# A change to a kernel

A Trainium2 kernel in raw Bass. Each change is traced through the code before it is run; then its result is given, and at the end why.

## The inputs

From the reference program:

~~~python
kernel_name = 'mk_rec_standalone_d1_rec_r8_2b2dd8'
_drawn_inputs = setup_inputs
def setup_inputs(seed: int=0):
    np.random.seed(seed)
    _w = jnp.asarray
    def _rec_inputs():
        import jax
        import jax.numpy as jnp
        _rk = jax.random.key(seed)
        r_features = jax.random.uniform(jax.random.fold_in(_rk, 1), (1024, 2, 5128), jnp.float32, 0.0, 1)
        r_stm = 0.00782532 + 1.00527 * jax.random.normal(jax.random.fold_in(_rk, 2), (1024, 2, 1), jnp.float32)
        return (r_features, r_stm)
    r_features, r_stm = _rec_inputs()
    def _L0_rec_setup():
        import jax, jax.numpy as jnp
        import numpy as np
        B, P, NUM_FEATURES, M = (512, 2, 5128, 512)
        key = jax.random.key(seed)
        ks = jax.random.split(key, 8)
        return {'features': jax.random.uniform(ks[0], (B, P, NUM_FEATURES), dtype=jnp.float32), 'stm': jax.random.normal(ks[1], (B, P, 1), dtype=jnp.float32), 'W_ft': jax.random.normal(ks[2], (M, NUM_FEATURES), dtype=jnp.float32) * 0.01, 'b_ft': jax.random.normal(ks[3], (M,), dtype=jnp.float32) * 0.01, 'W1': jax.random.normal(ks[4], (32, 2 * M), dtype=jnp.float32) * 0.05, 'b1': jax.random.normal(ks[5], (32,), dtype=jnp.float32) * 0.05, 'W2': jax.random.normal(ks[6], (1, 32), dtype=jnp.float32) * 0.1, 'b2': jax.random.normal(ks[7], (1,), dtype=jnp.float32) * 0.1}
    _L0_rec_all = _L0_rec_setup()
    _L0_rec_in = {k: v for k, v in _L0_rec_all.items() if k in ('W_ft', 'b_ft', 'W1', 'b1', 'W2', 'b2')}
    del _L0_rec_all
    return {'r_features': r_features, 'r_stm': r_stm, 'L0_rec_W_ft': _L0_rec_in['W_ft'], 'L0_rec_b_ft': _L0_rec_in['b_ft'], 'L0_rec_W1': _L0_rec_in['W1'], 'L0_rec_b1': _L0_rec_in['b1'], 'L0_rec_W2': _L0_rec_in['W2'], 'L0_rec_b2': _L0_rec_in['b2']}
def setup_inputs(seed=0):
    import zlib
    import numpy as np
    out = dict(_drawn_inputs(seed))
    spreads = {}
    factors = {'L0_rec_b_ft': 2.797}
    for name, (base, spread) in spreads.items():
        noise = np.random.default_rng([zlib.crc32(name.encode()), seed]).standard_normal(out[name].shape)
        drawn = base * np.exp(spread * noise) if base else spread * noise
        out[name] = jnp.asarray(drawn.astype(out[name].dtype))
    for name, factor in factors.items():
        out[name] = (out[name] * factor).astype(out[name].dtype)
    return out
~~~

## The kernel

This version passes the check below.

~~~python
from contextlib import ExitStack
import concourse.bass as bass
from concourse import mybir
F32 = mybir.dt.float32
F32R = mybir.dt.float32r
ALU = mybir.AluOpType
ACT = mybir.ActivationFunctionType
P = 128
BANK = 512
WARM_UP = 22
K_PAIRS = 20
COLS = 1024
MH = 256
PASSES = 3
STEPS = PASSES * K_PAIRS + K_PAIRS // 2
STAGED = 4
OPEN = 12
RAW = 6
RAW_HOME = 4
HI = 3
OPEN_HALVES = ((0, 0), (1, 0), (2, 0), (0, 1), (3, 0), (1, 1), (2, 1), (3, 1)) + tuple(
    (g, pos) for g in range(STAGED, OPEN) for pos in range(2))
TURN = 2 * K_PAIRS
LATE_S2 = STAGED
HALVES = (((0, 0, 0), (1, 1, 4)), ((1, 1, 0), (0, 0, 4)), ((1, 0, 0), (0, 1, 4)), ((0, 0, 0), (1, 1, 0)))
def pass_of(g):
    f = min(g // K_PAIRS, PASSES)
    return f, g - f * K_PAIRS
def feature_net(nc, x_p, w_p, x_rest, w_rest, stm, b_ft, w1_t, b1, w2_t, b2, out):
    L1 = w1_t.shape[2]
    Q = P // L1
    QB = BANK // Q
    M = 2 * MH
    UT = M // P
    PERSP = COLS // BANK
    KT1 = PERSP * UT
    R = 8
    ctx = ExitStack()
    with ctx:
        base = (nc.sbuf_base + 63) // 64 * 64
        place = [base]
        def sb(name, shape, dt=F32, at=None):
            nbytes = 4
            for n in shape[1:]:
                nbytes *= n
            offset = place[0] if at is None else at
            if at is None:
                place[0] += (nbytes + 63) // 64 * 64
            return nc.alloc_sbuf_tensor_at(name, shape, dt, offset=offset)
        def sem(name):
            return ctx.enter_context(nc.semaphore(name))
        CST = 2 * RAW_HOME
        TST = CST + 4
        KEPT = 2 * RAW
        OUT = TST + 8
        xs_at = place[0]
        xs = sb("xs", [P, TST + K_PAIRS, COLS])
        x_lo = [sb("x_lo_home", [P, CST, COLS], F32R, at=xs_at),
                sb("x_lo_early", [P, 4, COLS], F32R, at=xs_at + 4 * CST * COLS),
                sb("x_lo_late", [P, 4, COLS], F32R, at=xs_at + 4 * TST * COLS)]
        ws_at = place[0]
        ws = sb("ws", [P, KEPT + K_PAIRS, MH])
        w_lo = sb("w_lo", [P, RAW, 2, MH], F32R, at=ws_at)
        x_hi = sb("x_hi", [P, HI, 2, COLS], F32R)
        w_hi = sb("w_hi", [P, HI, 2, MH], F32R)
        c_at = place[0]
        c_early = sb("c_early", [P, 2, 2 * COLS])
        c_late = sb("c_late", [P, 2, 2 * COLS], at=xs_at + 4 * CST * COLS)
        c_all = [c_early[:, 0, :], c_early[:, 1, :], c_late[:, 0, :], c_late[:, 1, :]]
        open_x = sb("open_x", [P, STAGED, COLS], at=c_at)
        xr_raw = sb("xr_raw", [P, 2, COLS], at=c_at)
        wr_raw = sb("wr_raw", [P, 3, MH], at=c_at + 8 * COLS)
        xr_low = sb("xr_low", [P, 2, COLS], F32R, at=c_at)
        wr_low = sb("wr_low", [P, 3, MH], F32R, at=c_at + 8 * COLS)
        xr_at = place[0]
        xr = sb("xr", [P, 2, COLS], F32R)
        open_w = sb("open_w", [P, STAGED, MH], at=xr_at)
        wr = sb("wr", [P, 3, MH], F32R)
        stm_at = xs_at + 4 * (TST + 4) * COLS
        stm_all = sb("stm_all", [P, 2, COLS], at=stm_at)
        part = sb("part", [P, 2, BANK], at=stm_at + 8 * COLS)
        hid = sb("hid", [P, 2, QB], at=stm_at + 12 * COLS)
        res = sb("res", [Q, 2, QB], at=stm_at + 13 * COLS)
        b_ft_col = sb("b_ft_col", [P, UT])
        w1_sb = sb("w1_sb", [P, KT1, L1])
        b1_col = sb("b1_col", [P, 1])
        add_up = sb("add_up", [P, L1])
        w2_diag = sb("w2_diag", [P, Q])
        b2_col = sb("b2_col", [Q, 1])
        idle = sb("idle", [P, BANK // 2], mybir.dt.bfloat16)
        sums = ctx.enter_context(nc.psum_tensor("sums", [P, 8, BANK], F32))
        x_loaded = [sem(f"x_loaded{j}") for j in range(RAW)]
        w_loaded = [sem(f"w_loaded{j}") for j in range(RAW)]
        t_loaded = [sem(f"t_loaded{j}") for j in range(RAW)]
        s_loaded = [sem(f"s_loaded{j}") for j in range(RAW)]
        open_w_loaded = [sem(f"open_w_loaded{j}") for j in range(STAGED)]
        open_x_loaded = [sem(f"open_x_loaded{j}") for j in range(STAGED + 1)]
        open_hi = sem("open_hi")
        open_lo = sem("open_lo")
        a_done = sem("a_done")
        x_sum = sem("x_sum")
        w_sum = sem("w_sum")
        s_kept = sem("s_kept")
        x_hi_ready = sem("x_hi_ready")
        w_hi_ready = sem("w_hi_ready")
        x_lo_ready = sem("x_lo_ready")
        w_lo_ready = sem("w_lo_ready")
        step_done = sem("step_done")
        bank_full = sem("bank_full")
        drained = sem("drained")
        seeded = sem("seeded")
        idle_zeroed = sem("idle_zeroed")
        rest_loaded = sem("rest_loaded")
        rest_hi = sem("rest_hi")
        rest_signed = sem("rest_signed")
        rest_low = sem("rest_low")
        rest_ready = sem("rest_ready")
        const_zeroed = sem("const_zeroed")
        add_up_built = sem("add_up_built")
        b_loaded = sem("b_loaded")
        head_loaded = sem("head_loaded")
        stm_loaded = sem("stm_loaded")
        c_sum = sem("c_sum")
        act_ready = sem("act_ready")
        last_sum = sem("last_sum")
        l1_full = sem("l1_full")
        part_ready = sem("part_ready")
        l1_summed = sem("l1_summed")
        hid_ready = sem("hid_ready")
        l2_full = sem("l2_full")
        res_ready = sem("res_ready")
        stored = sem("stored")
        REST_DMAS = P // (2 * R) + Q
        HEAD_DMAS = 2 + 2 * Q
        def slot(g):
            return g % RAW if g < TURN else (g - TURN) % RAW
        def raw_x(g):
            n = slot(g)
            if n < RAW_HOME:
                return 2 * n
            return (CST if g < TURN else TST) + 2 * (n - RAW_HOME)
        def raw_w(g):
            return 2 * slot(g)
        def x_pair(g):
            f, k = pass_of(g)
            i = raw_x(g)
            j = TST + k if f < 2 else i + 1
            return xs[:, i:j + 1:j - i, :]
        def low_x(g):
            n = slot(g)
            if n < RAW_HOME:
                return x_lo[0][:, 2 * n:2 * n + 2, :]
            n = 2 * (n - RAW_HOME)
            return x_lo[1 if g < TURN else 2][:, n:n + 2, :]
        def w_pair(g):
            f, k = pass_of(g)
            i = raw_w(g)
            j = KEPT + k if f == 1 else i + 1
            return ws[:, i:j + 1:j - i, :]
        def loads_x(g):
            f, _ = pass_of(g)
            return 0 if g < STAGED else 2 if f == PASSES else 1
        def loads_w(g):
            f, _ = pass_of(g)
            return 2 if f == PASSES else 1
        def x_count(g):
            return 16 * sum(loads_x(i) for i in range(g + 1) if slot(i) == slot(g))
        def w_count(g):
            return 16 * sum(loads_w(i) for i in range(g + 1) if slot(i) == slot(g))
        def t_count(k):
            return 16 * (k // RAW + 1)
        def later(g):
            return g - OPEN + 1
        def pieces(g, pos):
            if (g, pos) == (0, 0) or (g < STAGED and pos == 1):
                return (0, BANK), (BANK, COLS)
            return ((0, COLS),)
        def halves_before(n):
            return sum(1 + len(pieces(*half)) for half in OPEN_HALVES[:n])
        def x_sums(g):
            return g + 1 + min(g + 1, STAGED)
        def kept_count(g):
            f, k = pass_of(g)
            if f == 0:
                return max(g + 1 - LATE_S2, 0)
            return K_PAIRS - LATE_S2 + k + 1 if f == 1 and k < LATE_S2 else K_PAIRS
        block = ctx.enter_context(nc.Block())
        @block.sync
        def _(sp):
            sp.dma_start(open_x[:, 0, 0:BANK], x_p[0, :, 0, 0:BANK]).then_inc(open_x_loaded[0], 16)
            sp.dma_start(open_x[:, 0, BANK:COLS], x_p[0, :, 0, BANK:COLS]).then_inc(open_x_loaded[STAGED], 16)
            for g, pos in OPEN_HALVES[1:2 * STAGED]:
                if pos == 0:
                    if g > 1:
                        sp.dma_start(open_w[:, g, :], w_p[g, :, 0, :]).then_inc(open_w_loaded[g], 16)
                    sp.dma_start(open_x[:, g, :], x_p[g, :, 0, :]).then_inc(open_x_loaded[g], 16)
                else:
                    sp.dma_start(ws[:, raw_w(g) + 1, :], w_p[g, :, 1, :]).then_inc(w_loaded[g], 16)
                    sp.dma_start(ws[:, KEPT + g, :], w_p[g, :, 2, :]).then_inc(s_loaded[g], 16)
                    sp.dma_start(xs[:, TST + g, :], x_p[g, :, 1, :]).then_inc(t_loaded[g], 16)
            for g in range(STAGED, STEPS):
                f, k = pass_of(g)
                if g in (TURN + RAW_HOME, TURN + RAW_HOME + 1):
                    sp.wait_ge(x_sum, x_sums(TURN + 2 * (g - TURN - RAW_HOME) + 1))
                elif TURN <= g < TURN + RAW_HOME:
                    sp.wait_ge(step_done, g - RAW_HOME + 1)
                elif g >= RAW:
                    sp.wait_ge(step_done, g - RAW + 1)
                i, j, n = raw_w(g), raw_x(g), slot(g)
                if f == 0:
                    sp.dma_start(ws[:, i:i + 2, :], w_p[k, :, 0:2, :]).then_inc(w_loaded[n], 16)
                    sp.dma_start(ws[:, KEPT + k, :], w_p[k, :, 2, :]).then_inc(s_loaded[n], 16)
                    sp.dma_start(xs[:, j, :], x_p[k, :, 0, :]).then_inc(x_loaded[n], 16)
                    sp.dma_start(xs[:, TST + k, :], x_p[k, :, 1, :]).then_inc(t_loaded[n], 16)
                elif f == 1:
                    sp.dma_start(ws[:, i:i + 2, :], w_p[k, :, 0:2, :]).then_inc(w_loaded[n], 16)
                    sp.dma_start(xs[:, j:j + 2, :], x_p[k, :, 1:3, :]).then_inc(x_loaded[n], 16)
                elif f == 2:
                    sp.dma_start(ws[:, i:i + 2, :], w_p[k, :, 2:4, :]).then_inc(w_loaded[n], 16)
                    sp.dma_start(xs[:, j:j + 2, :], x_p[k, :, 2:4, :]).then_inc(x_loaded[n], 16)
                else:
                    for pos in range(2):
                        sp.dma_start(ws[:, i + pos, :], w_p[2 * k + pos, :, 3, :]).then_inc(w_loaded[n], 16)
                        sp.dma_start(xs[:, j + pos, :], x_p[2 * k + pos, :, 3, :]).then_inc(x_loaded[n], 16)
                if g == TURN + 10:
                    sp.wait_ge(x_sum, x_sums(TURN + 5))
                    sp.dma_start(stm_all[:, :, :].rearrange("p h n -> p (h n)"),
                                 stm.rearrange("(a n) -> a n", a=1).broadcast_to([P, 2 * COLS]))\
                        .then_inc(stm_loaded, 16)
            for n, h in enumerate((1, 0)):
                sp.wait_ge(res_ready, n + 1)
                sp.dma_start(out.rearrange("(h q n) -> h q n", h=2, q=Q)[h], res[:, h, :]).then_inc(stored, 16)
            sp.wait_ge(stored, 32)
        @block.gpsimd
        def _(pool):
            pool.memset(add_up[:, :], 0.0).then_inc(add_up_built, 1)
            pool.memset(b1_col[:, :], 0.0).then_inc(const_zeroed, 1)
            pool.memset(w2_diag[:, :], 0.0).then_inc(const_zeroed, 1)
            for g in range(P // L1):
                pool.wait_ge(add_up_built, g + 1)
                pool.affine_select(out=add_up[:, :], in_=add_up[:, :], compare_op=ALU.not_equal, fill=1.0,
                                   base=-L1 * g, pattern=[[-1, L1]], channel_multiplier=1)\
                    .then_inc(add_up_built, 1)
            pool.wait_ge(step_done, 9)
            pool.dma_start(b_ft_col[:, :], b_ft).then_inc(b_loaded, 16)
            pool.dma_start(xr_raw[:, :, :], x_rest).then_inc(rest_loaded, 16)
            pool.dma_start(wr_raw[:, 0:2, :], w_rest).then_inc(rest_loaded, 16)
            pool.dma_start(w1_sb[:, :, :], w1_t).then_inc(head_loaded, 16)
            pool.wait_ge(const_zeroed, 2)
            pool.dma_start(b1_col[0:L1, :], b1).then_inc(head_loaded, 16)
            for q in range(Q):
                pool.dma_start(w2_diag[q * L1:(q + 1) * L1, q:q + 1], w2_t).then_inc(head_loaded, 16)
                pool.dma_start(b2_col[q:q + 1, :], b2).then_inc(head_loaded, 16)
            pool.wait_ge(rest_low, 1)
            for q in range(R, P, 2 * R):
                pool.dma_start(xr[q:q + R, :, :].bitcast(F32), xr_low[q:q + R, :, :].bitcast(F32))\
                    .then_inc(rest_ready, 16)
            pool.wait_ge(rest_low, 2)
            for q in range(2 * R, P, 4 * R):
                pool.dma_start(wr[q:q + 2 * R, :, :].bitcast(F32), wr_low[q:q + 2 * R, :, :].bitcast(F32))\
                    .then_inc(rest_ready, 16)
        @block.scalar
        def _(sc):
            def open_half(n, g, pos):
                if g >= HI:
                    sc.wait_ge(step_done if pos else a_done, g - HI + 1)
                if pos == 0 and g < STAGED:
                    sc.wait_ge(open_w_loaded[g], 16)
                    nc.scalar.activation(w_hi[:, g % HI, 0, :], open_w[:, g, :], ACT.Copy).then_inc(open_hi, 1)
                    sc.wait_ge(open_x_loaded[g], 16)
                    for i, (a, b) in enumerate(pieces(g, 0)):
                        if i:
                            sc.wait_ge(open_x_loaded[STAGED], 16)
                        nc.scalar.activation(x_hi[:, g % HI, 0, a:b], open_x[:, g, a:b], ACT.Copy).then_inc(open_hi, 1)
                elif pos == 0:
                    sc.wait_ge(w_loaded[slot(g)], w_count(g))
                    nc.scalar.activation(w_hi[:, g % HI, 0, :], ws[:, raw_w(g), :], ACT.Copy).then_inc(open_hi, 1)
                    sc.wait_ge(x_loaded[slot(g)], x_count(g))
                    nc.scalar.activation(x_hi[:, g % HI, 0, :], xs[:, raw_x(g), :], ACT.Copy).then_inc(open_hi, 1)
                else:
                    sc.wait_ge(w_sum, g + 1)
                    nc.scalar.activation(w_hi[:, g % HI, 1, :], ws[:, raw_w(g) + 1, :], ACT.Copy)\
                        .then_inc(open_hi, 1)
                    parts = pieces(g, 1)
                    for i, (a, b) in enumerate(parts):
                        sc.wait_ge(x_sum, x_sums(g) - len(parts) + i + 1)
                        nc.scalar.activation(x_hi[:, g % HI, 1, a:b], xs[:, TST + g, a:b], ACT.Copy)\
                            .then_inc(open_hi, 1)
            def round_step(g):
                f, k = pass_of(g)
                sc.wait_ge(step_done, g - HI + 1)
                if f < PASSES:
                    sc.wait_ge(w_sum, g + 1)
                    if f == 1 and k < LATE_S2:
                        sc.wait_ge(s_kept, kept_count(g))
                else:
                    sc.wait_ge(w_loaded[slot(g)], w_count(g))
                nc.scalar.activation(w_hi[:, g % HI, :, :], w_pair(g), ACT.Copy).then_inc(w_hi_ready, 1)
                if f < PASSES:
                    sc.wait_ge(x_sum, x_sums(g))
                else:
                    sc.wait_ge(x_loaded[slot(g)], x_count(g))
                nc.scalar.activation(x_hi[:, g % HI, :, :], x_pair(g), ACT.Copy).then_inc(x_hi_ready, 1)
            def seed(b):
                sc.wait_ge(drained, 16 + b + 1)
                nc.scalar.activation(sums[:, b, :], c_all[0][:, b * BANK:(b + 1) * BANK], ACT.Identity,
                                     bias=b_ft_col[:, b // 2:b // 2 + 1]).then_inc(seeded, 1)
            def drain(f):
                for b in range(8):
                    if b < 7:
                        sc.wait_ge(bank_full, 7 * f + b + 1)
                    else:
                        sc.wait_ge(step_done, K_PAIRS * (f + 1))
                    half, n = divmod(b, 4)
                    src = sums[:, b, :]
                    cols = slice(n * BANK, (n + 1) * BANK)
                    if f == 0:
                        nc.scalar.activation(c_all[half][:, cols], src, ACT.Copy).then_inc(drained, 1)
                    elif f == 1:
                        bias = b_ft_col[:, 2 + n // 2:3 + n // 2]
                        if half == 0:
                            nc.scalar.activation(c_all[2][:, cols], src, ACT.Copy).then_inc(drained, 1)
                        else:
                            nc.scalar.activation(c_all[3][:, cols], src, ACT.Identity, bias=bias)\
                                .then_inc(drained, 1)
                    else:
                        m = 2 * half + n // 2
                        to = xs[:, OUT + 2 * half + n // 2, (n % 2) * BANK:(n % 2 + 1) * BANK]
                        nc.scalar.activation(to, src, ACT.Identity, bias=b_ft_col[:, m:m + 1])\
                            .then_inc(drained, 1)
                        if 1 <= b <= 4:
                            seed(b - 1)
            for g in range(2):
                sc.dma_start(open_w[:, g, :], w_p[g, :, 0, :]).then_inc(open_w_loaded[g], 16)
            for n, (g, pos) in enumerate(OPEN_HALVES):
                open_half(n, g, pos)
            for g in range(OPEN, STEPS):
                if g == 15:
                    sc.wait_ge(rest_loaded, 16 * 2)
                    nc.scalar.activation(xr[:, :, :], xr_raw[:, :, :], ACT.Copy).then_inc(rest_hi, 1)
                    sc.wait_ge(rest_signed, 1)
                    nc.scalar.activation(wr[:, :, :], wr_raw[:, :, :], ACT.Copy).then_inc(rest_hi, 1)
                if g == K_PAIRS + 2:
                    sc.wait_ge(rest_ready, 16 * REST_DMAS)
                    drain(0)
                if g == TURN + 2:
                    sc.wait_ge(b_loaded, 16)
                    drain(1)
                if g == 3 * K_PAIRS + 2:
                    drain(2)
                round_step(g)
            sc.wait_ge(head_loaded, 16 * HEAD_DMAS)
            for n, h in enumerate((1, 0)):
                sc.wait_ge(l1_full, n + 1)
                nc.scalar.activation(part[:, h, :], sums[:, 4 + n, :], ACT.Identity,
                                     bias=b1_col[:, 0:1]).then_inc(part_ready, 1)
        @block.vector
        def _(dve):
            def open_low(n, g, pos):
                before = halves_before(n)
                if pos == 0 and g < STAGED:
                    w_src, x_src = open_w[:, g, :], open_x[:, g, :]
                elif pos == 0:
                    w_src, x_src = ws[:, raw_w(g), :], xs[:, raw_x(g), :]
                else:
                    w_src, x_src = ws[:, raw_w(g) + 1, :], xs[:, TST + g, :]
                dve.wait_ge(open_hi, before + 1)
                nc.vector.tensor_tensor(w_lo[:, slot(g), pos, :], w_src, w_hi[:, g % HI, pos, :].bitcast(F32),
                                        ALU.subtract).then_inc(open_lo, 1)
                for i, (a, b) in enumerate(pieces(g, pos)):
                    dve.wait_ge(open_hi, before + 2 + i)
                    nc.vector.tensor_tensor(low_x(g)[:, pos, a:b], x_src[:, a:b],
                                            x_hi[:, g % HI, pos, a:b].bitcast(F32), ALU.subtract)\
                        .then_inc(open_lo, 1)
            def sums_of(g):
                f, k = pass_of(g)
                i, j, n = raw_w(g), raw_x(g), slot(g)
                staged = g < STAGED
                dve.wait_ge(w_loaded[n], w_count(g))
                if f == 0:
                    if staged:
                        dve.wait_ge(open_w_loaded[g], 16)
                    dve.wait_ge(s_loaded[n], t_count(k))
                    nc.vector.tensor_tensor(ws[:, i + 1, :], ws[:, i + 1, :], ws[:, KEPT + k, :], ALU.add)\
                        .then_inc(w_sum, 1)
                    dve.wait_ge(t_loaded[n], t_count(k))
                    if staged:
                        dve.wait_ge(open_x_loaded[g], 16)
                        if g == 0:
                            dve.wait_ge(open_x_loaded[STAGED], 16)
                    else:
                        dve.wait_ge(x_loaded[n], x_count(g))
                    b11 = open_x[:, g, :] if staged else xs[:, j, :]
                    for a, b in pieces(g, 1):
                        nc.vector.tensor_tensor(xs[:, TST + k, a:b], xs[:, TST + k, a:b], b11[:, a:b],
                                                ALU.subtract).then_inc(x_sum, 1)
                    if k >= LATE_S2:
                        dve.wait_ge(w_sum, g + 1)
                        nc.vector.tensor_tensor(ws[:, KEPT + k, :], ws[:, i + 1, :], ws[:, i, :], ALU.subtract)\
                            .then_inc(s_kept, 1)
                elif f == 1:
                    nc.vector.tensor_tensor(ws[:, i, :], ws[:, i, :], ws[:, i + 1, :], ALU.subtract)\
                        .then_inc(w_sum, 1)
                    if k < LATE_S2:
                        dve.wait_ge(w_sum, g + 1)
                        nc.vector.tensor_tensor(ws[:, KEPT + k, :], ws[:, KEPT + k, :], ws[:, i, :], ALU.subtract)\
                            .then_inc(s_kept, 1)
                    dve.wait_ge(x_loaded[n], x_count(g))
                    nc.vector.tensor_tensor(x_pair(g), xs[:, j + 1:j + 2, :].broadcast_to([P, 2, COLS]),
                                            x_pair(g), ALU.subtract).then_inc(x_sum, 1)
                elif f == 2:
                    dve.wait_ge(s_kept, K_PAIRS)
                    nc.vector.tensor_tensor(ws[:, i + 1, :], ws[:, i + 1, :], ws[:, KEPT + k, :], ALU.subtract)\
                        .then_inc(w_sum, 1)
                    dve.wait_ge(x_loaded[n], x_count(g))
                    nc.vector.tensor_tensor(xs[:, j + 1, :], xs[:, j + 1, :], xs[:, TST + k, :], ALU.subtract)\
                        .then_inc(x_sum, 1)
            def low_step(g):
                dve.wait_ge(s_kept, kept_count(g))
                dve.wait_ge(w_hi_ready, later(g))
                nc.vector.tensor_tensor(w_lo[:, slot(g), :, :], w_pair(g),
                                        w_hi[:, g % HI, :, :].bitcast(F32), ALU.subtract).then_inc(w_lo_ready, 1)
                dve.wait_ge(x_hi_ready, later(g))
                nc.vector.tensor_tensor(low_x(g), x_pair(g),
                                        x_hi[:, g % HI, :, :].bitcast(F32), ALU.subtract).then_inc(x_lo_ready, 1)
            def combine(block_, m, other, after):
                cols = slice(m * COLS, (m + 1) * COLS)
                dve.wait_ge(drained, after)
                nc.vector.tensor_tensor(c_all[block_][:, cols], c_all[block_][:, cols], other, ALU.add)\
                    .then_inc(c_sum, 1)
            def scale(block_, h, m, summed):
                cols = slice(m * COLS, (m + 1) * COLS)
                dve.wait_ge(stm_loaded, 16)
                dve.wait_ge(c_sum, summed)
                nc.vector.tensor_tensor(c_all[block_][:, cols], c_all[block_][:, cols],
                                        stm_all[:, h, :], ALU.mult).then_inc(c_sum, 1)
            def clip(block_, summed):
                dve.wait_ge(c_sum, summed)
                nc.vector.tensor_scalar(c_all[block_][:, :], c_all[block_][:, :], 0.0, 1.0, ALU.max, ALU.min)\
                    .then_inc(act_ready, 1)
            def hidden(n, h):
                dve.wait_ge(l1_summed, n + 1)
                nc.vector.tensor_scalar(hid[:, h, :], sums[:, 6 + n, 0:QB], 0.0, 1.0,
                                        ALU.max, ALU.min).then_inc(hid_ready, 1)
            def result(n, h):
                dve.wait_ge(head_loaded, 16 * HEAD_DMAS)
                dve.wait_ge(l2_full, n + 1)
                nc.vector.tensor_scalar(res[:, h, :], sums[0:Q, 4 + n, 0:QB],
                                        b2_col[:, 0:1], None, ALU.add).then_inc(res_ready, 1)
            nc.vector.memset(idle[:, :], 0.0).then_inc(idle_zeroed, 1)
            for n, (g, pos) in enumerate(OPEN_HALVES):
                if pos if g < STAGED else not pos:
                    sums_of(g)
                open_low(n, g, pos)
            sums_of(OPEN)
            fourth = PASSES * K_PAIRS
            for g in range(OPEN, STEPS):
                if g + 1 < STEPS:
                    sums_of(g + 1)
                if g == 13:
                    dve.wait_ge(rest_loaded, 16 * 2)
                    nc.vector.tensor_scalar(wr_raw[:, 2, :], wr_raw[:, 1, :], -1.0, None, ALU.mult)\
                        .then_inc(rest_signed, 1)
                low_step(g)
                if g == 15:
                    dve.wait_ge(rest_hi, 1)
                    nc.vector.tensor_tensor(xr_low[:, :, :], xr_raw[:, :, :], xr[:, :, :].bitcast(F32),
                                            ALU.subtract).then_inc(rest_low, 1)
                if g == 17:
                    dve.wait_ge(rest_hi, 2)
                    nc.vector.tensor_tensor(wr_low[:, :, :], wr_raw[:, :, :], wr[:, :, :].bitcast(F32),
                                            ALU.subtract).then_inc(rest_low, 1)
                for m in range(2):
                    cols = slice(m * COLS, (m + 1) * COLS)
                    if g == TURN + 5 + m:
                        combine(3, m, c_all[2][:, cols], 16)
                    if g == TURN + 8 + m:
                        dve.wait_ge(c_sum, m + 1)
                        combine(3, m, c_all[1][:, cols], 16)
                    if g == TURN + 14 + m:
                        scale(3, 1, m, m + 3)
                if g == TURN + 17:
                    clip(3, 6)
                if g == fourth + 2:
                    for m in range(2):
                        combine(1, m, xs[:, OUT + m, :], 24)
                if g == fourth + 3:
                    for m in range(2):
                        scale(1, 1, m, m + 7)
                    clip(1, 10)
                if g == fourth + 4:
                    for m in range(2):
                        combine(2, m, xs[:, OUT + 2 + m, :], 24)
                if g == fourth + 5:
                    for m in range(2):
                        scale(2, 0, m, m + 11)
                    clip(2, 14)
            for b in range(4):
                cols = slice(b * BANK, (b + 1) * BANK)
                dve.wait_ge(bank_full, 7 * PASSES + b + 1)
                nc.vector.scalar_tensor_tensor(out=c_all[0][:, cols], in0=sums[:, b, :], scalar=1.0,
                                               in1=stm_all[:, 0, (b % 2) * BANK:(b % 2 + 1) * BANK],
                                               op0=ALU.mult, op1=ALU.mult).then_inc(last_sum, 1)
                dve.wait_ge(last_sum, b + 1)
                nc.vector.tensor_scalar(c_all[0][:, cols], c_all[0][:, cols], 0.0, 1.0, ALU.max, ALU.min)\
                    .then_inc(act_ready, 1)
            hidden(0, 1)
            hidden(1, 0)
            result(0, 1)
            result(1, 0)
        @block.tensor
        def _(pe):
            def product(bank, w, x, m, c, start, stop=False):
                return nc.tensor.matmul(sums[:, bank, :], w[:, m * P:(m + 1) * P], x[:, c * BANK:(c + 1) * BANK],
                                        start=start, stop=stop, skip_group_check=True)
            def operands(g, wpos, xpos):
                return (w_hi[:, g % HI, wpos, :], w_lo[:, slot(g), wpos, :],
                        x_hi[:, g % HI, xpos, :], low_x(g)[:, xpos, :])
            def open_products(n, g, pos):
                before = halves_before(n)
                _, _, bank = HALVES[0][pos]
                wh, wl, xh, xl = operands(g, pos, pos)
                split = len(pieces(g, pos)) > 1
                for c in range(PERSP):
                    if split or c == 0:
                        pe.wait_ge(open_hi, before + 2 + c)
                    for m in range(2):
                        product(bank + m * 2 + c, wh, xh, m, c, g == 0)
                pe.wait_ge(open_lo, before + 1)
                for m in range(2):
                    for c in range(PERSP):
                        product(bank + m * 2 + c, wl, xh, m, c, False)
                for c in range(PERSP):
                    if split or c == 0:
                        pe.wait_ge(open_lo, before + 2 + c)
                    for m in range(2):
                        mm = product(bank + m * 2 + c, wh, xl, m, c, False)
                mm.then_inc(step_done if pos else a_done, 1)
            def step(g):
                f, k = pass_of(g)
                last = g == STEPS - 1 or (f < PASSES and k == K_PAIRS - 1)
                for n, (wpos, xpos, bank) in enumerate(HALVES[f]):
                    wh, wl, xh, xl = operands(g, wpos, xpos)
                    first = k == 0 and (n == 0 or f < PASSES)
                    start = first and (f == 0 or (f == 1 and bank == 4))
                    if n == 0:
                        pe.wait_ge(w_hi_ready, later(g))
                        pe.wait_ge(x_hi_ready, later(g))
                        if last:
                            pe.wait_ge(w_lo_ready, later(g))
                            pe.wait_ge(x_lo_ready, later(g))
                    for m in range(2):
                        for c in range(PERSP):
                            b = bank + m * 2 + c
                            if first:
                                if f < PASSES:
                                    pe.wait_ge(drained, 8 * (f - 1) + b + 1)
                                else:
                                    pe.wait_ge(seeded, b + 1)
                            product(b, wh, xh, m, c, start)
                            if last and f < PASSES:
                                product(b, wh, xl, m, c, False)
                                mm = product(b, wl, xh, m, c, False, stop=True)
                                if not (n == 1 and m == 1 and c == PERSP - 1):
                                    mm.then_inc(bank_full, 1)
                        if last and f < PASSES:
                            continue
                        if n == 0 and m == 0 and not last:
                            pe.wait_ge(w_lo_ready, later(g))
                            pe.wait_ge(x_lo_ready, later(g))
                        for c in range(PERSP):
                            product(bank + m * 2 + c, wh, xl, m, c, False)
                        for c in range(PERSP):
                            mm = product(bank + m * 2 + c, wl, xh, m, c, False)
                mm.then_inc(step_done, 1)
            def closing():
                g = STEPS - 1
                pe.wait_ge(w_lo_ready, later(g))
                pe.wait_ge(x_lo_ready, later(g))
                for m in range(2):
                    for c in range(PERSP):
                        b = m * 2 + c
                        for pos in range(2):
                            wh, wl, xh, xl = operands(g, pos, pos)
                            product(b, wh, xh, m, c, False)
                            product(b, wh, xl, m, c, False)
                            mm = product(b, wl, xh, m, c, False, stop=pos == 1)
                        mm.then_inc(bank_full, 1)
                add_halves(0, 1, True)
                add_halves(1, 0, False)
                for b in range(3):
                    first_layer_of_bank(b)
                first_layer_of_bank(3).then_inc(l1_summed, 1)
                second_layer(0, 1)
                second_layer(1, 0)
            def rest_rows(bank, w_block, h):
                for m in range(2):
                    for c in range(PERSP):
                        q = 32 * (m * 2 + c)
                        nc.tensor.matmul(sums[:, bank + m * 2 + c, :], wr[q:q + 32, w_block, m * P:(m + 1) * P],
                                         xr[q:q + 32, h, c * BANK:(c + 1) * BANK], start=False, stop=False,
                                         skip_group_check=True)
            def first_layer(n, h, block_, mg, start, stop):
                for m in range(2):
                    for c in range(PERSP):
                        q = (c * 2 + m) * L1
                        mm = nc.tensor.matmul(sums[q:q + L1, 4 + n, :], w1_sb[:, c * UT + 2 * mg + m, :],
                                              c_all[block_][:, (m * 2 + c) * BANK:(m * 2 + c + 1) * BANK],
                                              start=start, stop=stop)
                return mm
            def first_layer_of_bank(b):
                m, c = divmod(b, PERSP)
                pe.wait_ge(act_ready, 3 + b + 1)
                for q in range(Q):
                    mm = nc.tensor.matmul(sums[q * L1:(q + 1) * L1, 7, 0:QB], w1_sb[:, c * UT + m, :],
                                          c_all[0][:, b * BANK + q * QB:b * BANK + (q + 1) * QB],
                                          start=False, stop=b == 3, skip_group_check=True)
                return mm
            def add_halves(n, h, whole):
                pe.wait_ge(part_ready, n + 1)
                for q in range(Q):
                    mm = nc.tensor.matmul(sums[q * L1:(q + 1) * L1, 6 + n, 0:QB], add_up[:, :],
                                          part[:, h, q * QB:(q + 1) * QB], start=True, stop=whole,
                                          skip_group_check=True)
                if whole:
                    mm.then_inc(l1_summed, 1)
            def second_layer(n, h):
                pe.wait_ge(hid_ready, n + 1)
                nc.tensor.matmul(sums[0:Q, 4 + n, 0:QB], w2_diag[:, :], hid[:, h, :],
                                 start=True, stop=True).then_inc(l2_full, 1)
            pe.wait_ge(idle_zeroed, 1)
            for _ in range(WARM_UP):
                nc.tensor.matmul(sums[:, 7, 0:BANK // 2], idle[:, 0:P], idle[:, :], start=True, stop=True)
            for n, (g, pos) in enumerate(OPEN_HALVES):
                open_products(n, g, pos)
            for g in range(OPEN, STEPS - 1):
                step(g)
                if g == K_PAIRS + 9:
                    pe.wait_ge(rest_ready, 16 * REST_DMAS)
                    rest_rows(4, 1, 1)
                if g == TURN + 9:
                    rest_rows(0, 0, 1)
                    rest_rows(4, 1, 0)
                    rest_rows(4, 2, 1)
            pe.wait_ge(head_loaded, 16 * HEAD_DMAS)
            pe.wait_ge(add_up_built, 1 + Q)
            pe.wait_ge(drained, 24)
            pe.wait_ge(act_ready, 2)
            first_layer(0, 1, 1, 0, True, False)
            first_layer(0, 1, 3, 1, False, True).then_inc(l1_full, 1)
            pe.wait_ge(act_ready, 3)
            first_layer(1, 0, 2, 1, True, True).then_inc(l1_full, 1)
            rest_rows(0, 0, 0)
            closing()
def kernel(**inputs):
    import numpy as np
    import concourse.bacc as bacc
    from concourse.bass_utils import run_bass_kernel_spmd
    arr = {k: np.asarray(v) for k, v in inputs.items()}
    x = arr["r_features"]
    w = arr["L0_rec_W_ft"]
    B, PERSP, F = x.shape
    half = B // 2
    full = 2 * K_PAIRS * P
    x_t = x.reshape(2, half, PERSP, F).transpose(3, 0, 2, 1).reshape(F, 2, PERSP * half)
    x_k = x_t[:full].reshape(K_PAIRS, 2, P, 2, COLS)
    x_p = np.stack([x_k[:, 0, :, 0], x_k[:, 0, :, 1], x_k[:, 1, :, 1], x_k[:, 1, :, 0]], axis=2)
    w_k = w.T[:full].reshape(K_PAIRS, 2, P, 2, MH)
    w_p = np.stack([w_k[:, 0, :, 0], w_k[:, 0, :, 1], w_k[:, 1, :, 1], w_k[:, 1, :, 0]], axis=2)
    rest = F - full
    x_rest = np.ascontiguousarray(np.tile(x_t[full:], (P // rest, 1, 1)))
    w_rest = np.ascontiguousarray(np.tile(w.T[full:].reshape(rest, 2, MH), (P // rest, 1, 1)))
    laid_out = {
        "x_p": np.ascontiguousarray(x_p),
        "w_p": np.ascontiguousarray(w_p),
        "x_rest": x_rest,
        "w_rest": w_rest,
        "stm": np.ascontiguousarray(
            arr["r_stm"].reshape(2, half, PERSP).transpose(0, 2, 1)).reshape(-1),
        "b_ft": np.ascontiguousarray(arr["L0_rec_b_ft"].reshape(-1, 128).T),
        "w1_t": np.ascontiguousarray(arr["L0_rec_W1"].T.reshape(-1, 128, 32).transpose(1, 0, 2)),
        "b1": arr["L0_rec_b1"].reshape(-1, 1),
        "w2_t": np.ascontiguousarray(arr["L0_rec_W2"].T),
        "b2": arr["L0_rec_b2"].reshape(1, 1),
    }
    nc = bacc.Bacc("TRN2", target_bir_lowering=False, num_devices=1, dynamic_dma_scratch_size=4096)
    args = [nc.dram_tensor(k, a.shape, mybir.dt.from_np(a.dtype), kind="ExternalInput").ap()
            for k, a in laid_out.items()]
    out = nc.dram_tensor("out", (B,), F32, kind="ExternalOutput").ap()
    feature_net(nc, *args, out)
    r = run_bass_kernel_spmd(nc, [laid_out], core_ids=[0])
    return r.results[0]["out"].reshape(B, 1)
~~~

## The check

Each version is built for the chip and then run in the instruction-level simulator with its race detector on. The run must end, and the outputs must be finite and agree with the reference within bounds. A version can fail by a data race, a semaphore race, a deadlock, NaN or inf, wrong values, a read of memory that it has not written, or a refusal by the build. The simulator fills memory that was never written with NaN and refuses most reads of bytes that still belong to an earlier tile.

## Change 1, to the kernel above

~~~diff
--- before.py
+++ after.py
@@ -7,6 +7,7 @@
 ACT = mybir.ActivationFunctionType
 P = 128
 BANK = 512
+HALF = 256
 WARM_UP = 22
 K_PAIRS = 20
 COLS = 1024
@@ -22,6 +23,7 @@
     (g, pos) for g in range(STAGED, OPEN) for pos in range(2))
 TURN = 2 * K_PAIRS
 LATE_S2 = STAGED
+CLOSING = ((0, 0, 0, BANK), (1, 1, 0, BANK), (2, 2, 0, BANK), (3, 3, 0, HALF), (3, 4, HALF, BANK))
 HALVES = (((0, 0, 0), (1, 1, 4)), ((1, 1, 0), (0, 0, 4)), ((1, 0, 0), (0, 1, 4)), ((0, 0, 0), (1, 1, 0)))
 def pass_of(g):
     f = min(g // K_PAIRS, PASSES)
@@ -109,6 +111,7 @@
         bank_full = sem("bank_full")
         drained = sem("drained")
         seeded = sem("seeded")
+        half_moved = sem("half_moved")
         idle_zeroed = sem("idle_zeroed")
         rest_loaded = sem("rest_loaded")
         rest_hi = sem("rest_hi")
@@ -354,6 +357,9 @@
                 sc.wait_ge(l1_full, n + 1)
                 nc.scalar.activation(part[:, h, :], sums[:, 4 + n, :], ACT.Identity,
                                      bias=b1_col[:, 0:1]).then_inc(part_ready, 1)
+            sc.wait_ge(step_done, STEPS - 2)
+            sc.wait_ge(part_ready, 1)
+            nc.scalar.activation(sums[:, 4, HALF:BANK], sums[:, 3, HALF:BANK], ACT.Copy).then_inc(half_moved, 1)
         @block.vector
         def _(dve):
             def open_low(n, g, pos):
@@ -495,13 +501,13 @@
                     for m in range(2):
                         scale(2, 0, m, m + 11)
                     clip(2, 14)
-            for b in range(4):
-                cols = slice(b * BANK, (b + 1) * BANK)
-                dve.wait_ge(bank_full, 7 * PASSES + b + 1)
-                nc.vector.scalar_tensor_tensor(out=c_all[0][:, cols], in0=sums[:, b, :], scalar=1.0,
-                                               in1=stm_all[:, 0, (b % 2) * BANK:(b % 2 + 1) * BANK],
+            for n, (b, src, lo, hi) in enumerate(CLOSING):
+                cols = slice(b * BANK + lo, b * BANK + hi)
+                dve.wait_ge(bank_full, 7 * PASSES + n + 1)
+                nc.vector.scalar_tensor_tensor(out=c_all[0][:, cols], in0=sums[:, src, lo:hi], scalar=1.0,
+                                               in1=stm_all[:, 0, (b % 2) * BANK + lo:(b % 2) * BANK + hi],
                                                op0=ALU.mult, op1=ALU.mult).then_inc(last_sum, 1)
-                dve.wait_ge(last_sum, b + 1)
+                dve.wait_ge(last_sum, n + 1)
                 nc.vector.tensor_scalar(c_all[0][:, cols], c_all[0][:, cols], 0.0, 1.0, ALU.max, ALU.min)\
                     .then_inc(act_ready, 1)
             hidden(0, 1)
@@ -574,23 +580,25 @@
                             mm = product(bank + m * 2 + c, wl, xh, m, c, False)
                 mm.then_inc(step_done, 1)
             def closing():
-                g = STEPS - 1
-                pe.wait_ge(w_lo_ready, later(g))
-                pe.wait_ge(x_lo_ready, later(g))
-                for m in range(2):
-                    for c in range(PERSP):
-                        b = m * 2 + c
+                pe.wait_ge(w_lo_ready, later(STEPS - 1))
+                pe.wait_ge(x_lo_ready, later(STEPS - 1))
+                for n, (b, dst, lo, hi) in enumerate(CLOSING):
+                    m, c = divmod(b, PERSP)
+                    if dst != b:
+                        pe.wait_ge(half_moved, 1)
+                    for g in (STEPS - 2, STEPS - 1):
                         for pos in range(2):
                             wh, wl, xh, xl = operands(g, pos, pos)
-                            product(b, wh, xh, m, c, False)
-                            product(b, wh, xl, m, c, False)
-                            mm = product(b, wl, xh, m, c, False, stop=pos == 1)
-                        mm.then_inc(bank_full, 1)
+                            for w, x in ((wh, xh), (wh, xl), (wl, xh)):
+                                mm = nc.tensor.matmul(sums[:, dst, lo:hi], w[:, m * P:(m + 1) * P],
+                                                      x[:, c * BANK + lo:c * BANK + hi], start=False,
+                                                      stop=g == STEPS - 1 and pos == 1, skip_group_check=True)
+                    mm.then_inc(bank_full, 1)
                 add_halves(0, 1, True)
                 add_halves(1, 0, False)
-                for b in range(3):
-                    first_layer_of_bank(b)
-                first_layer_of_bank(3).then_inc(l1_summed, 1)
+                for n, (b, _, lo, hi) in enumerate(CLOSING):
+                    mm = first_layer_of_bank(n, b, lo // QB, hi // QB)
+                mm.then_inc(l1_summed, 1)
                 second_layer(0, 1)
                 second_layer(1, 0)
             def rest_rows(bank, w_block, h):
@@ -608,10 +616,10 @@
                                               c_all[block_][:, (m * 2 + c) * BANK:(m * 2 + c + 1) * BANK],
                                               start=start, stop=stop)
                 return mm
-            def first_layer_of_bank(b):
+            def first_layer_of_bank(n, b, q_from, q_to):
                 m, c = divmod(b, PERSP)
-                pe.wait_ge(act_ready, 3 + b + 1)
-                for q in range(Q):
+                pe.wait_ge(act_ready, 3 + n + 1)
+                for q in range(q_from, q_to):
                     mm = nc.tensor.matmul(sums[q * L1:(q + 1) * L1, 7, 0:QB], w1_sb[:, c * UT + m, :],
                                           c_all[0][:, b * BANK + q * QB:b * BANK + (q + 1) * QB],
                                           start=False, stop=b == 3, skip_group_check=True)
@@ -633,7 +641,7 @@
                 nc.tensor.matmul(sums[:, 7, 0:BANK // 2], idle[:, 0:P], idle[:, :], start=True, stop=True)
             for n, (g, pos) in enumerate(OPEN_HALVES):
                 open_products(n, g, pos)
-            for g in range(OPEN, STEPS - 1):
+            for g in range(OPEN, STEPS - 2):
                 step(g)
                 if g == K_PAIRS + 9:
                     pe.wait_ge(rest_ready, 16 * REST_DMAS)
~~~

### Trace

1. Hunks in order.
- `HALF = 256` and `CLOSING` add five closing units (b, dst, lo, hi). The last, `(3, 4, HALF, BANK)`, takes bank 3's upper columns into bank 4.
- `half_moved` is a new semaphore.
- Scalar: after the two `part` activations come two waits and a copy from `sums[:, 3, 256:512]` to `sums[:, 4, 256:512]`.
- Vector: the final loop runs five units instead of four, touching `bank_full`, `last_sum`, `act_ready` and `c_all[0]`.
- Tensor `closing`: covers steps 68 and 69 over `CLOSING`, with a `half_moved` wait.
- `first_layer_of_bank` takes a q range and a unit number.
- Tensor main loop: `range(OPEN, STEPS - 2)`, so the last `step` is 67.

2. Step counts. STEPS = 3*20 + 10 = 70. `step_done` gets 12 increments from the opening halves with pos 1 and 56 from steps 12..67, so 68 in total. Its largest waiters are scalar `round_step(69)` with 69-3+1 = 67, sync at g=69 with 69-6+1 = 64, `drain(2)` with 60, and the new wait `STEPS - 2` = 68. All are reachable. Does withholding step 68 block a producer? `w_hi` for 68 is slot 2 and waits for 66; for 69 it is slot 0 and waits for 67. Both arrive before `closing`, so there is no cycle.

3. Operands of steps 68 and 69. `slot(68)` = 28%6 = 4 and `slot(69)` = 29%6 = 5. Their low parts are in separate slots of `w_lo` and in `x_lo_late` pairs 0:2 and 2:4. Sync issues no load after g=69. PE waits `w_lo_ready` and `x_lo_ready` at `later(69)` = 58. Vector produces low parts in order and reads the high parts after their semaphores, so 58 also covers step 68 and both high operands. This access is ordered.

4. `last` in `step`: with g at most 67 and f=3, it is never true for pass 3, and the `w_lo_ready` wait under `not last` runs. The `bank_full` base is 7*3 = 21 from passes 0 to 2. The closing adds five, to 26, and vector waits 22..26. `act_ready` reaches 3 from the clips, then 4..8, and PE waits 3+n+1 = 4..8. `last_sum` runs 1..5 with waits 1..5. The counts close.

5. Shapes. QB = 512/4 = 128. The q ranges are 0..4 three times, then 0..2 and 2..4, so each (b, q) is taken once. For n=3 the columns are 1536:1792, for n=4 they are 1792:2048. The `stm_all` slices are 512:768 and 768:1024, matching widths of 256. Matmul N = 256 fits a bank. The final `mm` carries `l1_summed` to 2, which `hidden(1, 0)` waits for. Nothing fails here.

6. Is the moved accumulator seeded correctly in bank 4? `first_layer(0, ...)` starts a group in each of the four quadrants over all 512 columns of bank 4, so the bits end up set. Per the Trainium skill's PSUM page, a ScalarE write leaves `has_written` alone and a matmul without `first_mm` adds where the bit is set. The copy's nonzero fp32 data would therefore be accumulated onto. The old contents were read by the n=0 `part` activation, and `sc.wait_ge(part_ready, 1)` places the overwrite after that read. ScalarE may read and write PSUM with fp32, so the operand is legal.

7. Later users of bank 4: `second_layer(0, 1)` writes `sums[0:Q, 4, 0:QB]` with start=True. It waits `hid_ready` 1, which vector raises after its five-unit loop, so vector's read of bank 4's upper half is over. This closes through vector's own order and that semaphore.

8. Is the source of the copy final when it is read? The new lines are:
`sc.wait_ge(step_done, STEPS - 2)`
`sc.wait_ge(part_ready, 1)`
`nc.scalar.activation(sums[:, 4, HALF:BANK], sums[:, 3, HALF:BANK], ACT.Copy)`.
PE's order after step 67 is: `first_layer(0, ...)` with `l1_full` to 1, wait `act_ready` 3, `first_layer(1, ...)` with `l1_full` to 2, then `rest_rows(0, 0, 0)`, then `closing()`. `rest_rows(0, 0, 0)` at m=1, c=1 has q = 96 and writes `sums[:, 0 + 3, :]`, all 512 columns of bank 3, with start=False. It carries no semaphore increment.
What scalar has seen by the copy is `l1_full` 2, `step_done` 68 and `part_ready` 1. `l1_full` 2 is raised by the matmul issued before `rest_rows`, and `step_done` 68 is earlier still. `part_ready` is scalar's own. None covers the `rest_rows` write.

9. Could the reverse direction order them, with PE held until the copy is done? PE's only wait on the copy is `pe.wait_ge(half_moved, 1)` at n=4, after `rest_rows`. So the PE accumulation into `sums[:, 3, 256:512]` and the ScalarE read of those same bytes are unordered both ways. Scalar still has the `part` activation for n=1 before the copy, which makes it likely in time that the four rest matmuls finish first, but that is a delay and not an order. Should the copy come first, the remainder rows' product would be missing from the upper half of the last bank.

10. A second place: unit n=3, `(3, 3, 0, HALF)`, issues twelve matmuls into `sums[:, 3, 0:256]` with no wait on `half_moved`, since `dst == b`. The scalar copy reads bank 3's other columns and may still be running. The PSUM page says different engines on one bank and quadrant collide whatever the columns. Vector's n=3 read of bank 3 after `bank_full` 25 is likewise unordered with the scalar read. On the likely timing the copy ends while units 0..2 run, but again no semaphore says so.

11. Do any other waits rescue step 8? `w_lo_ready` and `x_lo_ready` in `closing` come from vector and do not involve the copy. `bank_full` 22, the first signal after `rest_rows`, is waited on only by vector, and scalar waits on nothing vector raises afterwards. The gap stands.

12. Weighing. Counts, shapes, slots, accumulate bits and bank 4's reuse hold up. The fault is the copy out of bank 3, whose waits stop short of `rest_rows(0, 0, 0)`, which writes the same bytes. It is missing from the ordering on every schedule, so a race detector should report it before values are compared. The bank sharing with unit n=3 comes second, and wrong values would only follow from an unlucky timing. The forecast is a data race on PSUM bank 3.

Verdict before the run: it fails with a data race (chance of passing: 8 in 100).

### Result

The version failed with a data race.

~~~text
PsumBankConflict: PSUM bank conflict (core 0): Activation READ(sums) and the earlier PE WRITE(sums) both use PSUM bank 3, partitions 0-31, and nothing orders them: the earlier instruction is PE instruction #1686 and engine Activation is only synchronized with PE instructions through #1682.
Prior Instruction I-3753 :  PE Matmult out=[dt.float32@sums_set+1536:[[4096, 128], [1, 512]]] in=[dt.float32r@xr_64_set+197120:[[2048, 32], [1, 512]], dt.float32r@wr_66_set+73856:[[768, 32], [1, 128]]] start_tensor_calc=False stop_tensor_calc=False tile_size=(32, 128) tile_position=(96, 0) 
Current Instruction I-896 : ACT Activation wait:S[part_ready]>=1 out=[dt.float32@sums_set+2304:[[4096, 128], [1, 256]]] in=[dt.float32@sums_set+1792:[[4096, 128], [1, 256]], 0, 1, 0] func=ActivationFunctionType.Copy  update:S[half_moved]++1
~~~

## Trying a fix

Steps 8 and 9 found this: Activation I-896, the copy out of `sums` bank 3, has PE order only through #1682, the last `first_layer(1, ...)` matmul, and #1686 is the `rest_rows(0, 0, 0)` matmul at q = 96. Step 10's unit n=3 needs the copy finished too, and the same patch supplies that.

~~~diff
--- before.py
+++ after.py
@@ -585,5 +585,5 @@
                 for n, (b, dst, lo, hi) in enumerate(CLOSING):
                     m, c = divmod(b, PERSP)
-                    if dst != b:
+                    if b == 3:
                         pe.wait_ge(half_moved, 1)
                     for g in (STEPS - 2, STEPS - 1):
@@ -657,7 +657,7 @@
             first_layer(0, 1, 1, 0, True, False)
             first_layer(0, 1, 3, 1, False, True).then_inc(l1_full, 1)
+            rest_rows(0, 0, 0)
             pe.wait_ge(act_ready, 3)
             first_layer(1, 0, 2, 1, True, True).then_inc(l1_full, 1)
-            rest_rows(0, 0, 0)
             closing()
 def kernel(**inputs):
~~~

With `rest_rows(0, 0, 0)` ahead of the matmul that raises `l1_full` to 2, scalar's existing wait covers every earlier PE write of bank 3. Waiting for `half_moved` before unit n=3 keeps PE, and through `bank_full` 25 vector, off bank 3 until the copy ends. The copy needs nothing from `closing`, so no cycle arises, and no count changes. The remaining risk is how the simulator accumulates onto the value copied into bank 4, whose written-bits `first_layer(0, ...)` set. Chance of passing: 90 in 100.

The patched version passed the check.

The pass confirms that no reported conflict or wrong value remains; the patched version was not run on a chip. The patch cures the fault with existing signals. It gives up two overlaps: the `part` activation for n=1 now also waits for the four rest matmuls, and unit n=3 no longer runs beside the copy. The `if b == 3` hunk was not tested alone. The `step_done` wait before the copy is redundant in both versions, since the matmul that raises `l1_full` to 2 comes after step 67.

## Why change 1 failed

The deciding rule is in the message and the Trainium skill's PSUM page: different engines sharing a bank and quadrant need an order. In the earlier kernel the same unsignalled rows were safe: after them only Vector read banks 0 to 3, behind `bank_full`, raised by later PE matmuls.

A chip is exposed too: a collision is a hardware error with wrong data, and a copy taken early would lose the remainder term. The failing version was not run on one; the `part` activation may usually hide it.

The trace in hindsight. Step 8 decided it, and the message confirms it. Step 9 rightly found no order in the other direction. Step 10's second hazard, unit n=3 writing bank 3 while the copy may still read it, was not reported in the failing run. The patched version does not have it, since `if b == 3` makes both units of bank 3 wait for `half_moved`, and Vector's read through `bank_full` 25 then follows the copy. The pass agrees with the counts and the bank 4 reuse of steps 4 to 7 in the simulator.

To carry over. When a change gives another engine a new read of a PSUM bank, list every matmul into that bank up to the read, unsignalled ones included, and check that the reader's wait is raised at or after the last; then check that later accesses by other engines, reads included, to the same bank and quadrant are ordered after the read, even at other columns.
